# A change to a kernel

A Trainium2 kernel in Tile. Each change is traced through the code before it is run; then its result is given, and at the end why.

## The inputs

From the reference program:

~~~python
kernel_name = 'mk_xattn_ffn_d4_seqx_r8_09b288'
~~~

The reference program's inputs, by name, type and shape:

~~~text
x: float32 [4, 256, 256]
ctx_1024: float32 [4, 512, 128]
mask_BxS2_bf1: bool [4, 512]
L0_xattn_Wq: float32 [256, 256]
L0_xattn_bq: float32 [256]
L0_xattn_Wk: float32 [128, 256]
L0_xattn_bk: float32 [256]
L0_xattn_Wv: float32 [128, 256]
L0_xattn_bv: float32 [256]
L0_xattn_Wkv_dca: float32 [128, 512]
L0_xattn_bkv_dca: float32 [512]
L0_xattn_qn_w: float32 [16]
L0_xattn_qn_b: float32 [16]
L0_xattn_kn_w: float32 [16]
L0_xattn_kn_b: float32 [16]
L0_xattn_kn_dca_w: float32 [16]
L0_xattn_kn_dca_b: float32 [16]
L0_xattn_Wo: float32 [256, 256]
L0_xattn_bo: float32 [256]
L0_ffn_w_gate: float32 [256, 1024]
L0_ffn_w_up: float32 [256, 1024]
L0_ffn_w_down: float32 [1024, 256]
L1_xattn_Wq: float32 [256, 2048]
L1_xattn_Wk: float32 [128, 2048]
L1_xattn_Wv: float32 [128, 2048]
L1_xattn_Wo: float32 [2048, 256]
L1_xattn_gq: float32 [128]
L1_xattn_gk: float32 [128]
L1_ffn_in_gamma: float32 [256]
L1_ffn_in_beta: float32 [256]
L1_ffn_agg_w: float32 [256, 256]
L1_ffn_agg_b: float32 [256]
L1_ffn_pn_gamma: float32 [256]
L1_ffn_pn_beta: float32 [256]
L1_ffn_d1_w: float32 [256, 1024]
L1_ffn_d1_b: float32 [1024]
L1_ffn_d2_w: float32 [1024, 256]
L1_ffn_d2_b: float32 [256]
L1_ffn_bc_w: float32 [256, 256]
L1_ffn_bc_b: float32 [256]
L1_ffn_gate_w: float32 [256, 256]
L1_ffn_gate_b: float32 [256]
L1_ffn_out_gamma: float32 [256]
L1_ffn_out_beta: float32 [256]
L2_xattn_Wq: float32 [256, 2048]
L2_xattn_Wk: float32 [128, 1024]
L2_xattn_Wv: float32 [128, 1024]
L2_xattn_Wo: float32 [2048, 256]
L2_ffn_gate_w: float32 [64, 256]
L2_ffn_experts_w1: float32 [64, 176, 256]
L2_ffn_experts_w2: float32 [64, 256, 176]
L2_ffn_shared_gate_up: float32 [704, 256]
L2_ffn_shared_down: float32 [256, 352]
L3_xattn_Wq: float32 [256, 2048]
L3_xattn_Wk: float32 [128, 1024]
L3_xattn_Wv: float32 [128, 1024]
L3_xattn_Wo: float32 [2048, 256]
L3_ffn_gate_w: float32 [256, 32]
L3_ffn_w_gate: float32 [32, 256, 96]
L3_ffn_w_up: float32 [32, 256, 96]
L3_ffn_w_down: float32 [32, 96, 256]
~~~

## The kernel

This version passes the check below. Parts that the changes do not touch are left out, as marked.

~~~python
import math
from contextlib import ExitStack
import concourse.bass as bass
import concourse.tile as tile
from concourse import mybir
from concourse.masks import make_identity, make_upper_triangular
from concourse._compat import with_exitstack
F32 = mybir.dt.float32
U8 = mybir.dt.uint8
AF = mybir.ActivationFunctionType
ALU = mybir.AluOpType
AX = mybir.AxisListType
PSUM = bass.MemoryType.PSUM
DRAM = bass.MemoryType.DRAM
P = 128
B, S, D = 4, 256, 256
T = B * S
NT = T // P
NK = D // P
S2, DC = 512, 128
NKT = S2 // P
H = 16
CH = 512
NCH = T // CH
NEG = -1.0e30
LAYERS = ("a0", "f0", "a1", "f1", "a2", "f2", "a3", "f3")
def row(v, n):
    return v.unsqueeze(0).to_broadcast([n, v.shape[0]])
class Model:
    def __init__(self, ctx: ExitStack, tc: tile.TileContext, aps, out):
        self.tc, self.nc, self.aps, self.out = tc, tc.nc, aps, out
# ... lines 32 to 38 stand in the diff
        self.dram = pool("dram", 1, space=DRAM)
        self.n_copies = 0
        self.ident = self.const.tile([P, P], F32, name="ident")
        make_identity(nc, self.ident)
        self.half = self.const.tile([P, H], F32, name="half")
        nc.gpsimd.memset(self.half, -0.5)
        self.x = []
        for i in range(NT):
            x = self.const.tile([P, D], F32, name=f"x{i}")
            nc.sync.dma_start(x, aps["x"][i * P : (i + 1) * P, :])
# ... lines 49 to 62 stand in the diff
    def copy(self, out, in_):
        self.n_copies += 1
        if self.n_copies % 2:
            self.nc.scalar.copy(out, in_)
        else:
            self.nc.vector.tensor_copy(out, in_)
    def matmuls(self, out, pairs):
        last = len(pairs) - 1
        for n, (lhsT, rhs) in enumerate(pairs):
            self.nc.tensor.matmul(out, lhsT, rhs, start=n == 0, stop=n == last)
    def rsqrt(self, out, var, scale, eps, name):
        n = var.shape[-1]
        p = var.shape[0]
        t = self.stats.tile([P, H], F32, tag="rs", name=f"rs_{name}")
        self.nc.vector.tensor_scalar(t[:p, :n], var, scale, eps, ALU.mult, ALU.add)
        self.nc.gpsimd.tensor_tensor(out, t[:p, :n], self.half[:p, :n], ALU.pow)
    def normalize(self, out, x, eps, name):
        nc, p = self.nc, x.shape[0]
        st = self.stats.tile([P, 6], F32, tag="bn", name=f"bn_{name}")
        mv = self.stats.tile([P, 2], F32, tag="mv", name=f"mv_{name}")
        r = self.stats.tile([P, 1], F32, tag="rstd", name=f"rstd_{name}")
        nc.vector.bn_stats(st[:p], x)
        nc.vector.bn_aggr(mv[:p], st[:p])
        self.rsqrt(r[:p], mv[:p, 1:2], 1.0, eps, name)
        nc.vector.tensor_scalar(out, x, mv[:p, 0:1], r[:p], ALU.subtract, ALU.mult)
    def transposed(self, out, blocks, name):
        ps = self.held(f"tp_{name}")
        w = blocks[0].shape[0]
        for n, block in enumerate(blocks):
            self.nc.tensor.transpose(ps[:, n * w : (n + 1) * w], block, self.ident[:w, :w])
        self.copy(out, ps[:, : len(blocks) * w].rearrange("p (n w) -> p n w", w=w))
# ... lines 94 to 100 stand in the diff
                    xn = self.acts.tile([P, D], F32, tag="xn", name=f"xn_{tag}_{n}", bufs=3)
                else:
                    xn = keep.tile([P, D], F32, tag="xn_kept", name=f"xn_{tag}_{n}", bufs=NT)
                    self.kept.append(xn)
                self.normalize(xn, self.x[n], 1e-5, f"{tag}_{n}")
                self.transposed(
                    xT[:, :, i * P : (i + 1) * P],
                    [xn[:, k * P : (k + 1) * P] for k in range(NK)],
                    f"{tag}_{n}",
                )
            xnT.append(xT)
        return xnT
    def tokens(self, xnT, k, at, n):
        c, at = divmod(at, CH)
        return xnT[c][:, k, at : at + n]
    def add_to_x(self, i, ps):
        self.nc.vector.tensor_tensor(self.x[i], self.x[i], ps, ALU.add)
    def a0(self):
        nc, aps, tc = self.nc, self.aps, self.tc
        HD, DCA = 16, 16
        MAIN = S2 - DCA
        G = 4
        NG = H // G
# ... lines 124 to 138 stand in the diff
                nc.sync.dma_start(wo[32 * j : 32 * j + HD], wo_src[j])
            bq = self.load(cp.tile([P, D], F32, name="bq"), row(aps["L0_xattn_bq"], P))
            bo = self.load(cp.tile([P, D], F32, name="bo"), row(aps["L0_xattn_bo"], P))
            bkv = cp.tile([P, 2, D], F32, name="bkv")
            nc.sync.dma_start(bkv[:, 0, :], row(aps["L0_xattn_bk"], P))
            nc.sync.dma_start(bkv[:, 1, :], row(aps["L0_xattn_bv"], P))
            cut = MAIN - (NKT - 1) * P
            bkv3 = cp.tile([P, H, 2, HD], F32, name="bkv3")
            nc.sync.dma_start(
                bkv3[:cut].rearrange("p (t h) a d -> p t (h a d)", t=2)[:, 0], row(aps["L0_xattn_bk"], cut)
            )
# ... lines 150 to 152 left out
            bdca = aps["L0_xattn_bkv_dca"].rearrange("(t h d) -> t h d", t=2, h=H)
            for t in range(2):
                nc.sync.dma_start(bkv3[cut:, :, t, :], bdca[t].unsqueeze(0).to_broadcast([P - cut, H, HD]))
            affine = cp.tile([P, 6], F32, name="affine")
            nc.gpsimd.memset(affine, 0.0)
            for n, name in enumerate(("qn_w", "qn_b", "kn_w", "kn_b", "kn_dca_w", "kn_dca_b")):
                for j in range(G):
                    nc.sync.dma_start(affine[32 * j : 32 * j + HD, n : n + 1], aps[f"L0_xattn_{name}"].unsqueeze(1))
            q_affine = cp.tile([P, 2], F32, name="q_affine")
            nc.vector.tensor_scalar_mul(q_affine, affine[:, 0:2], SCALE)
            ctx3 = cp.tile([P, 2, B, P], F32, name="ctx3")
            nc.gpsimd.memset(ctx3, 0.0)
            nc.gpsimd.tensor_copy(ctx3[:, 0, :, :cut], self.ctxT[:, :, MAIN - cut : MAIN])
            nc.gpsimd.tensor_copy(ctx3[:, 1, :, cut:], self.ctxT[:, :, MAIN:])
            def head_norm(out, t, name):
                mean = p.tile([P, H], F32, tag="hmean", name=f"hm_{name}")
                nc.vector.tensor_reduce(mean, t, AX.X, ALU.add)
                nc.vector.tensor_scalar_mul(mean, mean, 1.0 / HD)
                cen = p.tile([P, H, HD], F32, tag="hcen", name=f"hc_{name}")
                nc.vector.tensor_tensor(cen, t, mean.unsqueeze(2).to_broadcast([P, H, HD]), ALU.subtract)
                sq = p.tile([P, H, HD], F32, tag="hsq", name=f"hs_{name}")
                nc.scalar.activation(sq, cen, AF.Square)
                var = p.tile([P, H], F32, tag="hvar", name=f"hv_{name}")
                nc.vector.tensor_reduce(var, sq, AX.X, ALU.add)
                r = p.tile([P, H], F32, tag="hr", name=f"hr_{name}")
# ... lines 178 to 196 left out
            xnT = self.normed("a0")
            def prepare(b):
                nonlocal n_pads
                qT = p.tile([P, NG, S], F32, tag="qT", name=f"qT_{b}")
                for i in range(S // P):
# ... lines 202 to 209 left out
                    nc.scalar.activation(
                        qT[:, :, i * P : (i + 1) * P], to_heads(pad, name), AF.Identity,
                        bias=q_affine[:, 1:2], scale=q_affine[:, 0:1],
                    )
                kT = p.tile([P, NG, S2], F32, tag="kT", name=f"kT_{b}")
                v = vs[b % 2]
                for kt in range(NKT):
# ... lines 217 to 226 left out
                    bias = bkv.rearrange("p t n -> p (t n)") if kt < NKT - 1 else bkv3.rearrange("p h t d -> p (h t d)")
# ... lines 228 to 234 left out
                    nc.scalar.activation(
                        kT[:, :, kt * P : kt * P + end], heads[:, :, :end], AF.Identity,
                        bias=affine[:, 3:4], scale=affine[:, 2:3],
                    )
                    if end < P:
                        nc.scalar.activation(
                            kT[:, :, kt * P + end : (kt + 1) * P], heads[:, :, end:], AF.Identity,
                            bias=affine[:, 5:6], scale=affine[:, 4:5],
# ... lines 243 to 250 left out
            prepared = prepare(0)
            for b in range(B):
                qT, kT, v = prepared
                cT = p.tile([P, NG, S], F32, tag="cT", name=f"cT_{b}", bufs=1)
                units = [(h, i) for h in range(H) for i in range(S // P)]
                weights, pending = {}, []
                def finish(h, i, pr):
                    if i == 0:
                        weights[h] = p.tile([P, NKT, S], F32, tag="PT", name=f"PT_{b}_{h}")
                    self.transposed(
                        weights[h][:, :, i * P : (i + 1) * P],
                        [pr[:, kt * P : (kt + 1) * P] for kt in range(NKT)], f"a0p_{b}_{h}_{i}",
                    )
                    if i == S // P - 1:
                        g, j = divmod(h, G)
                        if j == 0:
                            weights["out"] = self.held(f"pv_a0_{b}_{g}")
                        po = weights["out"]
                        self.matmuls(
                            po[32 * j : 32 * j + 32, :S], [(v[:, kt, h, :], weights[h][:, kt, :]) for kt in range(NKT)]
                        )
                        if j == G - 1:
                            self.copy(cT[:, g, :], po[:, :S])
                for h, i in units:
# ... lines 275 to 277 left out
                    if b + 1 < B and (h, i) == (H // 2, 0):
                        prepared = prepare(b + 1)
# ... lines 280 to 287 left out
    def softmax(self, p, ps, name, parts, mask=None, valid=None):
        nc = self.nc
        pr = p.tile([P, S2], F32, tag="probs", name=f"pr_{name}", bufs=4)
        st = self.stats.tile([P, 3, len(parts)], F32, tag=f"sm{len(parts)}", name=f"sm_{name}")
# ... lines 292 to 307 left out
    def attend(self, p, tag, b, heads, share, qT, kT, v, outT, mask=None, valid=None):
        NI = S // P
        pending, weights = [], {}
        def finish(n, h, i, pr):
            m = n % share
            if m == 0 and i == 0:
                weights[0] = p.tile([P, NKT, share * S], F32, tag="PT", name=f"PT_{tag}_{b}_{h}")
            wT, at = weights[0], m * S + i * P
            self.transposed(
                wT[:, :, at : at + P], [pr[:, kt * P : (kt + 1) * P] for kt in range(NKT)], f"{tag}p_{b}_{h}_{i}"
            )
            if m == share - 1 and i == NI - 1:
                po = self.held(f"pv_{tag}_{b}_{h}")
                self.matmuls(po[:, : share * S], [(v(h, kt), wT[:, kt, :]) for kt in range(NKT)])
                self.copy(
                    outT[:, h + 1 - share : h + 1, :], po[:, : share * S].rearrange("p (h t) -> p h t", h=share)
                )
        for n, h in enumerate(heads):
            for i in range(NI):
                ps = self.work(f"sc_{tag}_{b}_{h}_{i}")
                self.matmuls(ps, [(qT(h)[:, i * P : (i + 1) * P], kT(h))])
                pending.append((n, h, i, self.softmax(p, ps, f"{tag}_{b}_{h}_{i}", [(0, S2)], mask, valid)))
                if len(pending) > 3:
                    finish(*pending.pop(0))
        for unit in pending:
            finish(*unit)
    def project_out(self, tag, b, outT, wo):
        for i in range(S // P):
            ps = self.work(f"o_{tag}_{b}_{i}")
            self.matmuls(ps[:, :D], [(outT[:, h, i * P : (i + 1) * P], wo[:, h, :]) for h in range(H)])
            self.add_to_x(b * (S // P) + i, ps[:, :D])
    def f0(self):
        nc, aps, tc = self.nc, self.aps, self.tc
        I = 1024
        NI = I // P
        Q = I // 4
        wg = self.load(self.w8([P, NK, I], "f0wg"), aps["L0_ffn_w_gate"].rearrange("(k p) n -> p k n", p=P))
        wu = self.load(self.w8([P, NK, I], "f0wu"), aps["L0_ffn_w_up"].rearrange("(k p) n -> p k n", p=P))
        wd = self.load(self.w8([P, NI, D], "f0wd"), aps["L0_ffn_w_down"].rearrange("(k p) n -> p k n", p=P))
        with tc.tile_pool(name="f0", bufs=2) as p:
            xnT = self.normed("f0")
            def hidden(i):
                h = p.tile([P, I], F32, tag="h", name=f"h_{i}")
                for n in range(I // 512):
                    cols = slice(n * 512, (n + 1) * 512)
# ... lines 353 to 368 left out
                add, sub = ALU.add, ALU.subtract
                sums = (
                    ((0, 1), (0, 2), add, (0, 3), add),
                    ((1, 2), (1, 3), add, (0, 1), sub),
                    ((2, 3), (0, 2), sub, (1, 2), sub),
                    ((0, 3), (1, 3), add, (2, 3), add),
# ... lines 375 to 377 left out
                for m, (one, two, op1, three, op2) in enumerate(sums):
# ... lines 379 to 381 left out
                    nc.vector.scalar_tensor_tensor(hq[:, m, :], total[:, m, :], bound, hq[:, m, :], op, ALU.mult)
                return h
            def down(i, h):
                hT = p.tile([P, NI, P], F32, tag="hT", name=f"hT_{i}")
                for n in range(0, NI, 4):
# ... lines 387 to 389 left out
                ps = self.held(f"d_{i}")
                self.matmuls(ps[:, :D], [(hT[:, n, :], wd[:, n, :]) for n in range(NI)])
                self.add_to_x(i, ps[:, :D])
            before = None
            for i in range(NT):
                h = hidden(i)
                if before is not None:
                    down(i - 1, before)
                before = h
            down(NT - 1, before)
    def a1(self):
        nc, aps, tc = self.nc, self.aps, self.tc
# ... lines 402 to 414 stand in the diff
            nc.vector.tensor_scalar_mul(g[:, 0:1], g[:, 0:1], 1.0 / math.sqrt(HD))
            xnT = self.normed("a1")
            def head_rms(ps, outT, gain, name):
                sq = p.tile([P, HG * HD], F32, tag="sq", name=f"sq_{name}")
                nc.scalar.activation(sq, ps, AF.Square)
                ss = self.stats.tile([P, HG], F32, tag="ss", name=f"ss_{name}")
                nc.vector.tensor_reduce(ss, sq.rearrange("p (h d) -> p h d", h=HG), AX.X, ALU.add)
                r = self.stats.tile([P, HG], F32, tag="rr", name=f"rr_{name}")
                self.rsqrt(r, ss, 1.0 / HD, EPS, name)
                n = p.tile([P, HG, HD], F32, tag="nrm", name=f"nrm_{name}")
                nc.vector.tensor_tensor(
                    n, ps.rearrange("p (h d) -> p h d", h=HG), r.unsqueeze(2).to_broadcast([P, HG, HD]), ALU.mult
                )
                pt = self.held(f"t_{name}")
                for h in range(HG):
                    nc.tensor.transpose(pt[:, h * P : (h + 1) * P], n[:, h, :], self.ident)
                nc.scalar.mul(outT, pt.rearrange("p (h t) -> p h t", h=HG), gain)
            def prepare(b, hg):
                cols = slice(hg * HG * HD, (hg + 1) * HG * HD)
                qT = p.tile([P, HG, S], F32, tag="qT", name=f"qT1_{b}_{hg}")
                kT = p.tile([P, HG, S2], F32, tag="kT", name=f"kT1_{b}_{hg}")
                v = p.tile([P, NKT, HG * HD], F32, tag="v", name=f"v1_{b}_{hg}")
                for i in range(S // P):
                    name = f"a1q_{b}_{hg}_{i}"
                    ps = self.work(f"ps_{name}")
                    self.matmuls(ps, [(self.tokens(xnT, k, b * S + i * P, P), wq[:, k, cols]) for k in range(NK)])
                    head_rms(ps, qT[:, :, i * P : (i + 1) * P], g[:, 0:1], name)
                for kt in range(NKT):
                    name = f"a1k_{b}_{hg}_{kt}"
                    at = slice(kt * P, (kt + 1) * P)
                    ps = self.work(f"ps_{name}")
                    self.matmuls(ps, [(self.ctxT[:, b, at], wk[:, cols])])
                    head_rms(ps, kT[:, :, at], g[:, 1:2], name)
                    pv = self.work(f"pv_{name}")
                    self.matmuls(pv, [(self.ctxT[:, b, at], wv[:, cols])])
                    self.copy(v[:, kt, :], pv)
                return qT, kT, v
            groups = [(b, hg) for b in range(B) for hg in range(H // HG)]
            prepared = prepare(*groups[0])
            for n, (b, hg) in enumerate(groups):
                qT, kT, v = prepared
                if n + 1 < len(groups):
                    prepared = prepare(*groups[n + 1])
                if hg == 0:
                    outT = p.tile([P, H, S], F32, tag="outT", name=f"outT1_{b}", bufs=1)
                h0 = hg * HG
                self.attend(
                    p, "a1", b, range(h0, h0 + HG), 1,
                    lambda h: qT[:, h - h0, :], lambda h: kT[:, h - h0, :],
                    lambda h, kt: v[:, kt, (h - h0) * HD : (h - h0 + 1) * HD], outT,
# ... lines 465 to 507 stand in the diff
                mask = p.tile([P, S2], F32, tag="mask", name=f"mask_{tag}_{b}")
                nc.vector.tensor_copy(mask, m8)
                valid = p.tile([P, 1], F32, tag="valid", name=f"valid_{tag}_{b}")
# ... lines 511 to 538 stand in the diff
        self.gqa("a3", "L3")
    def f1(self):
        nc, aps, tc = self.nc, self.aps, self.tc
        HID, STEPS = 1024, 4
        NH = HID // P
        EPS = 1e-6
        w = self.w8([P, 3, NK, D], "f1w")
        for n, name in enumerate(("agg", "bc", "gate")):
            nc.sync.dma_start(w[:, n], aps[f"L1_ffn_{name}_w"].rearrange("(k p) n -> p k n", p=P))
        d1 = self.load(self.w8([P, NK, HID], "f1d1"), aps["L1_ffn_d1_w"].rearrange("(k p) n -> p k n", p=P))
        d2 = self.load(self.w8([P, NH, D], "f1d2"), aps["L1_ffn_d2_w"].rearrange("(k p) n -> p k n", p=P))
        with tc.tile_pool(name="f1c", bufs=1) as cp, tc.tile_pool(name="f1", bufs=2) as p:
            rows = {}
            for name in ("in_gamma", "in_beta", "agg_b", "pn_gamma", "pn_beta", "d2_b"):
                rows[name] = self.load(cp.tile([B, D], F32, name=name), row(aps[f"L1_ffn_{name}"], B))
            for name in ("bc_b", "gate_b", "out_gamma", "out_beta"):
                rows[name] = self.load(cp.tile([P, D], F32, name=name), row(aps[f"L1_ffn_{name}"], P))
            d1b = self.load(cp.tile([P, NH], F32, name="d1b"), aps["L1_ffn_d1_b"].rearrange("(n p) -> p n", p=P))
            self.kept = []
            xnT = self.normed("f1", keep=cp)
            xn = self.kept
            last = cp.tile([B, D], F32, name="last")
            for b in range(B):
                nc.sync.dma_start(last[b : b + 1, :], xn[(b + 1) * (S // P) - 1][P - 1 : P, :])
            def layer_norm(out, x, gamma, beta, name):
                self.normalize(out, x, EPS, name)
                nc.vector.tensor_tensor(out, out, gamma, ALU.mult)
                nc.vector.tensor_tensor(out, out, beta, ALU.add)
            def columns(x, name):
                xT = p.tile([P, NK, B], F32, tag="xT", name=f"xT_{name}")
                self.transposed(xT, [x[:, k * P : (k + 1) * P] for k in range(NK)], name)
                return xT
            t = p.tile([B, D], F32, tag="t", name="t_in")
            layer_norm(t, last, rows["in_gamma"], rows["in_beta"], "f1in")
            tT = columns(t, "f1in")
            thought = cp.tile([B, D], F32, name="thought")
            ps = self.held("agg")
            self.matmuls(ps[:B, :D], [(tT[:, k, :], w[:, 0, k, :]) for k in range(NK)])
            nc.vector.tensor_tensor(thought, ps[:B, :D], rows["agg_b"], ALU.add)
# ... lines 578 to 617 left out
    def route(self, p, tag, xnT, w, E, K, capacity=None):
        nc = self.nc
        combT = p.tile([E, T], F32, name=f"{tag}combT", bufs=1)
        PAD = 8 - K
# ... lines 622 to 628 left out
        for i in range(NT):
# ... lines 630 to 632 left out
            st = self.stats.tile([P, 5], F32, tag="route", name=f"st_{name}")
            pr = p.tile([P, E + PAD], F32, tag="pr", name=f"pr_{name}")
# ... lines 635 to 642 left out
            left = p.tile([P, E + PAD], F32, tag="left", name=f"left_{name}")
# ... lines 644 to 674 left out
    def accumulate(self, tag, jobs):
        nc = self.nc
        acc = [[self.held(f"acc_{tag}_{c}_{f}") for f in range(NK)] for c in range(NCH)]
        pending, n = [], [0] * NCH
# ... lines 679 to 684 left out
        for job in jobs:
            hidden, wd = job()
# ... lines 687 to 690 left out
        for unit in pending:
            down(*unit)
        return acc
    def add_features(self, p, tag, acc):
        for c in range(NCH):
            y = []
            for f in range(NK):
                t = p.tile([P, CH], F32, tag="y", name=f"y_{tag}_{c}_{f}")
                self.copy(t, acc[c][f])
                y.append(t)
            for i in range(CH // P):
                pt = self.work(f"yt_{tag}_{c}_{i}")
                for f in range(NK):
                    self.nc.tensor.transpose(pt[:, f * P : (f + 1) * P], y[f][:, i * P : (i + 1) * P], self.ident)
                self.add_to_x(c * (CH // P) + i, pt[:, :D])
    def f2(self):
        nc, aps, tc = self.nc, self.aps, self.tc
        E, I, K = 64, 176, 6
        SH = 2 * I
        GR = 8
        NJ = E * I // P
        sgu = self.w8([P, NK, 2 * SH], "f2sgu")
        self.load(sgu, aps["L2_sguT"].rearrange("(k p) n -> p k n", p=P))
        ns = -(-SH // P)
        sd = self.w8([P, ns, D], "f2sd")
# ... lines 716 to 718 left out
        w1 = aps["L2_w1T"].rearrange("(k p) n -> p k n", p=P)
        w2 = aps["L2_w2T"].rearrange("(j p) n -> p j n", p=P)
        with tc.tile_pool(name="f2", bufs=2) as p:
            gw = p.tile([P, NK, E], F32, name="f2gw", bufs=1)
            self.load(gw, aps["L2_gwT"].rearrange("(k p) n -> p k n", p=P))
            xnT = self.normed("f2")
            comb = self.route(p, "f2", xnT, gw, E, K)
            def shared(n):
                m = min(P, SH - n * P)
                def hidden(c):
                    pg, pu = self.work(f"sg_{n}_{c}"), self.work(f"su_{n}_{c}")
                    for ps, at in ((pg, n * P), (pu, SH + n * P)):
                        self.matmuls(ps[:m], [(sgu[:, k, at : at + m], xnT[c][:, k, :]) for k in range(NK)])
                    g = p.tile([P, CH], F32, tag="g", name=f"sgs_{n}_{c}", bufs=3)
                    nc.scalar.activation(g[:m], pg[:m], AF.Silu)
                    h = p.tile([P, CH], F32, tag="h", name=f"sh_{n}_{c}", bufs=3)
                    nc.vector.tensor_tensor(h[:m], pu[:m], g[:m], ALU.mult)
                    return h[:m]
                return lambda: (hidden, sd[:m, n, :])
            loaded = {}
# ... lines 739 to 746 stand in the diff
                    def hidden(c):
                        ps = self.work(f"e_{j}_{c}")
                        self.matmuls(ps, [(w1j[:, k, at : at + P], xnT[c][:, k, :]) for k in range(NK)])
                        g = p.tile([P, CH], F32, tag="g", name=f"g_{j}_{c}", bufs=3)
                        nc.scalar.activation(g, ps, AF.Silu)
                        h = p.tile([P, CH], F32, tag="h", name=f"h_{j}_{c}", bufs=3)
                        nc.vector.tensor_tensor(h, g, cb[:, c * CH : (c + 1) * CH], ALU.mult)
                        return h
                    return hidden, w2j[:, j % GR, :]
                return job
            acc = self.accumulate("f2", [shared(n) for n in range(ns)] + [routed(j) for j in range(NJ)])
            self.add_features(p, "f2", acc)
    def f3(self):
        nc, aps, tc = self.nc, self.aps, self.tc
        E, I, K = 32, 96, 8
        CAP = 2 * (T * K // E)
        GR = 8
        NJ = E * I // P
        wg = aps["L3_wgT"].rearrange("(k p) n -> p k n", p=P)
        wu = aps["L3_wuT"].rearrange("(k p) n -> p k n", p=P)
        wd = aps["L3_wd"].rearrange("(j p) n -> p j n", p=P)
        with tc.tile_pool(name="f3", bufs=2) as p:
            gw = p.tile([P, NK, E], F32, name="f3gw", bufs=1)
            self.load(gw, aps["L3_ffn_gate_w"].rearrange("(k p) n -> p k n", p=P))
            xnT = self.normed("f3")
            comb = self.route(p, "f3", xnT, gw, E, K, CAP)
            loaded = {}
            def routed(j):
# ... lines 775 to 783 stand in the diff
                    def hidden(c):
                        pg, pu = self.work(f"g3_{j}_{c}"), self.work(f"u3_{j}_{c}")
                        for ps, w in ((pg, wgj), (pu, wuj)):
                            self.matmuls(ps, [(w[:, k, at : at + P], xnT[c][:, k, :]) for k in range(NK)])
                        g = p.tile([P, CH], F32, tag="g", name=f"gs3_{j}_{c}", bufs=3)
                        nc.scalar.activation(g, pg, AF.Silu)
                        nc.gpsimd.tensor_tensor(g, g, cb[:, c * CH : (c + 1) * CH], ALU.mult)
                        h = p.tile([P, CH], F32, tag="h", name=f"h3_{j}_{c}", bufs=3)
                        nc.vector.tensor_tensor(h, pu, g, ALU.mult)
                        return h
                    return hidden, wdj[:, j % GR, :]
# ... lines 795 to 801 left out
def kernel_body(ctx: ExitStack, tc: tile.TileContext, aps, out, layers=LAYERS):
    model = Model(ctx, tc, aps, out)
    for layer in layers:
        getattr(model, layer)()
# ... lines 806 to 833 left out
def kernel(**inputs):
# ... lines 835 to 839 left out
    arrays, aps = {}, {}
    for name, a in _laid_out(inputs).items():
        arrays[f"in_{name}_dram"] = a
        aps[name] = nc.dram_tensor(
# ... lines 844 to 850 left out
~~~

## The check

Each version is built for the chip and then run in the instruction-level simulator with its race detector on. The run must end, and the outputs must be finite and agree with the reference within bounds. A version can fail by a data race, a semaphore race, a deadlock, NaN or inf, wrong values, a read of memory that it has not written, or a refusal by the build. The simulator fills memory that was never written with NaN and refuses most reads of bytes that still belong to an earlier tile. Tile gives a tile its slot at its first write; tiles of one tag take their slots in the order in which the code first writes them, while other ready work may be reordered; a deadlock over slots is found when the kernel is built.

## Change 1, to the kernel above

~~~diff
--- before.py
+++ after.py
@@ -32,7 +32,7 @@
         nc = self.nc
         pool = lambda name, bufs, **kw: ctx.enter_context(tc.tile_pool(name=name, bufs=bufs, **kw))
         self.const = pool("const", 1)
-        self.weights = pool("weights", 5)
+        self.weights = pool("weights", 3)
         self.stats = pool("stats", 4)
         self.acts = pool("acts", 4)
         self.psum = pool("psum", 4, space=PSUM)
@@ -49,14 +49,17 @@
             self.x.append(x)
         self.ctxT = self.const.tile([P, B, S2], F32, name="ctxT")
         nc.sync.dma_start(self.ctxT, aps["ctxT"].rearrange("d (b s) -> d b s", b=B))
+        self.ctx_rows = self.dram.tile([B, S2, DC], F32, name="ctx_rows")
+        for b in range(B):
+            rows = self.w8([P, NKT, DC], f"ctx_rows_{b}")
+            self.transposed(rows, [self.ctxT[:, b, kt * P : (kt + 1) * P] for kt in range(NKT)], f"ctx_{b}")
+            nc.sync.dma_start(self.ctx_rows[b].rearrange("(k p) d -> p k d", p=P), rows)
     def work(self, name):
         return self.psum.tile([P, 512], F32, tag="work", name=name)
     def held(self, name):
         return self.psum.tile([P, 512], F32, tag="held", name=name)
     def w8(self, shape, name):
         return self.weights.tile(shape, F32, tag="w8", name=name)
-    def w16(self, shape, name):
-        return self.weights.tile(shape, F32, tag="w16", name=name, bufs=2)
     def load(self, t, src):
         self.nc.sync.dma_start(t, src)
         return t
@@ -94,7 +97,7 @@
     def normed(self, tag, keep=None):
         xnT = []
         for c in range(NCH):
-            xT = self.acts.tile([P, NK, CH], F32, tag="xnT", name=f"xnT_{tag}_{c}")
+            xT = self.acts.tile([P, NK, CH], F32, tag="xnT", name=f"xnT_{tag}_{c}", bufs=2)
             for i in range(CH // P):
                 n = c * (CH // P) + i
                 if keep is None:
@@ -124,15 +127,15 @@
         SCALE = HD**-0.5
         EPS = 1e-6
         with tc.tile_pool(name="a0c", bufs=1) as cp, tc.tile_pool(name="a0", bufs=2) as p:
-            wq = self.load(self.w8([P, NK, D], "a0wq"), aps["L0_xattn_Wq"].rearrange("(k p) n -> p k n", p=P))
-            wkv = self.w8([P, 2, D], "a0wkv")
+            wq = self.load(cp.tile([P, NK, D], F32, name="a0wq"), aps["L0_xattn_Wq"].rearrange("(k p) n -> p k n", p=P))
+            wkv = cp.tile([P, 2, D], F32, name="a0wkv")
             nc.sync.dma_start(wkv[:, 0, :], aps["L0_xattn_Wk"])
             nc.sync.dma_start(wkv[:, 1, :], aps["L0_xattn_Wv"])
-            wdca = self.w8([P, H, 2, HD], "a0wdca")
+            wdca = cp.tile([P, H, 2, HD], F32, name="a0wdca")
             dca = aps["L0_xattn_Wkv_dca"].rearrange("c (t h d) -> c t h d", t=2, h=H)
             for t in range(2):
                 nc.sync.dma_start(wdca[:, :, t, :], dca[:, t])
-            wo = self.w8([P, NG, D], "a0wo")
+            wo = cp.tile([P, NG, D], F32, name="a0wo")
             nc.gpsimd.memset(wo, 0.0)
             wo_src = aps["L0_xattn_Wo"].rearrange("(g j d) n -> j d g n", g=NG, j=G)
             for j in range(G):
@@ -402,13 +405,13 @@
         HD = 128
         HG = 4
         EPS = 1e-5
-        wq = self.w16([P, NK, H * HD], "a1wq")
         wk, wv = self.w8([P, H * HD], "a1wk"), self.w8([P, H * HD], "a1wv")
-        self.load(wq, aps["L1_xattn_Wq"].rearrange("(k p) n -> p k n", p=P))
         self.load(wk, aps["L1_xattn_Wk"])
         self.load(wv, aps["L1_xattn_Wv"])
-        wo = self.load(self.w16([P, H, D], "a1wo"), aps["L1_xattn_Wo"].rearrange("(h p) n -> p h n", p=P))
         with tc.tile_pool(name="a1c", bufs=1) as cp, tc.tile_pool(name="a1", bufs=2) as p:
+            wq = cp.tile([P, NK, H * HD], F32, name="a1wq")
+            self.load(wq, aps["L1_xattn_Wq"].rearrange("(k p) n -> p k n", p=P))
+            wo = self.load(cp.tile([P, H, D], F32, name="a1wo"), aps["L1_xattn_Wo"].rearrange("(h p) n -> p h n", p=P))
             g = cp.tile([P, 2], F32, name="gqk")
             nc.sync.dma_start(g[:, 0:1], aps["L1_xattn_gq"].unsqueeze(1))
             nc.sync.dma_start(g[:, 1:2], aps["L1_xattn_gk"].unsqueeze(1))
@@ -465,43 +468,54 @@
                 )
                 if hg == H // HG - 1:
                     self.project_out("a1", b, outT, wo)
+    def weight_products(self, tag, layer, wqk, wvo):
+        nc, aps, tc = self.nc, self.aps, self.tc
+        HD, KV = 128, 8
+        SHARE = H // KV
+        with tc.tile_pool(name=f"{tag}st", bufs=2) as st:
+            for name, half in (("k", 0), ("v", 1)):
+                w = self.load(st.tile([P, KV * HD], F32, tag="w", name=f"{tag}w{name}"), aps[f"{layer}_xattn_W{name}"])
+                wT = st.tile([P, KV, DC], F32, tag="w", name=f"{tag}w{name}T")
+                for n in range(0, KV, 4):
+                    self.transposed(wT[:, n : n + 4, :], [w[:, m * HD : (m + 1) * HD] for m in range(n, n + 4)],
+                                    f"{tag}w{name}_{n}")
+                if half == 0:
+                    wq_src = aps[f"{layer}_xattn_Wq"].rearrange("(k p) n -> p k n", p=P)
+                    for hk in range(0, KV, 2):
+                        wq = self.load(st.tile([P, NK, 2 * SHARE * HD], F32, tag="wq", name=f"{tag}wq_{hk}"),
+                                       wq_src[:, :, hk * SHARE * HD : (hk + 2) * SHARE * HD])
+                        wqT = st.tile([P, NK, 2 * SHARE, P], F32, tag="wq", name=f"{tag}wqT_{hk}")
+                        for k in range(NK):
+                            self.transposed(wqT[:, k], [wq[:, k, m * HD : (m + 1) * HD] for m in range(2 * SHARE)],
+                                            f"{tag}wq_{hk}_{k}")
+                            ps = self.work(f"{tag}wqk_{hk}_{k}")
+                            for m in range(2 * SHARE):
+                                self.matmuls(ps[:, m * DC : (m + 1) * DC], [(wqT[:, k, m, :], wT[:, hk + m // SHARE, :])])
+                            nc.scalar.mul(
+                                wqk[:, k, hk * SHARE : (hk + 2) * SHARE, :],
+                                ps.rearrange("p (h d) -> p h d", d=DC), 1.0 / math.sqrt(HD),
+                            )
+                else:
+                    wo_src = aps[f"{layer}_xattn_Wo"].rearrange("(h p) n -> p h n", p=P)
+                    for hk in range(0, KV, 2):
+                        wo = self.load(st.tile([P, 2 * SHARE, D], F32, tag="wo", name=f"{tag}wo_{hk}"),
+                                       wo_src[:, hk * SHARE : (hk + 2) * SHARE, :])
+                        for m in range(2):
+                            h0 = (hk + m) * SHARE
+                            ps = self.work(f"{tag}wvo_{hk}_{m}")
+                            self.matmuls(ps, [(wT[:, hk + m, :], wo[:, m * SHARE : (m + 1) * SHARE, :])])
+                            self.copy(wvo[:, h0 : h0 + SHARE, :], ps.rearrange("p (h n) -> p h n", n=D))
     def gqa(self, tag, layer):
         nc, aps, tc = self.nc, self.aps, self.tc
         HD, KV = 128, 8
         SHARE = H // KV
-        VG = 4
-        wq = self.w16([P, NK, H * HD], f"{tag}wq")
-        wk, wv = self.w8([P, KV * HD], f"{tag}wk"), self.w8([P, KV * HD], f"{tag}wv")
-        self.load(wq, aps[f"{layer}_xattn_Wq"].rearrange("(k p) n -> p k n", p=P))
-        self.load(wk, aps[f"{layer}_xattn_Wk"])
-        self.load(wv, aps[f"{layer}_xattn_Wv"])
-        wo = self.w16([P, H, D], f"{tag}wo")
-        self.load(wo, aps[f"{layer}_xattn_Wo"].rearrange("(h p) n -> p h n", p=P))
-        with tc.tile_pool(name=tag, bufs=2) as p:
+        NI = S // P
+        with tc.tile_pool(name=f"{tag}w", bufs=1) as wp, ExitStack() as later:
+            wqk = wp.tile([P, NK, H, DC], F32, name=f"{tag}wqk")
+            wvo = wp.tile([P, H, D], F32, name=f"{tag}wvo")
+            self.weight_products(tag, layer, wqk, wvo)
+            p = later.enter_context(tc.tile_pool(name=tag, bufs=2))
             xnT = self.normed(tag)
-            def prepare(b, hk):
-                qT = p.tile([P, SHARE, S], F32, tag="qT", name=f"qT_{tag}_{b}_{hk}")
-                ps = self.work(f"q_{tag}_{b}_{hk}")
-                for m in range(SHARE):
-                    cols = slice((hk * SHARE + m) * HD, (hk * SHARE + m + 1) * HD)
-                    self.matmuls(
-                        ps[:, m * S : (m + 1) * S],
-                        [(wq[:, k, cols], self.tokens(xnT, k, b * S, S)) for k in range(NK)],
-                    )
-                nc.scalar.mul(qT, ps.rearrange("p (m t) -> p m t", m=SHARE), 1.0 / math.sqrt(HD))
-                kT = p.tile([P, S2], F32, tag="kT", name=f"kT_{tag}_{b}_{hk}")
-                ps = self.work(f"k_{tag}_{b}_{hk}")
-                self.matmuls(ps, [(wk[:, hk * HD : (hk + 1) * HD], self.ctxT[:, b, :])])
-                self.copy(kT, ps)
-                return qT, kT
-            def values(b, hv):
-                v = p.tile([P, NKT, VG * HD], F32, tag="v", name=f"v_{tag}_{b}_{hv}")
-                for kt in range(NKT):
-                    ps = self.work(f"v_{tag}_{b}_{hv}_{kt}")
-                    at = slice(kt * P, (kt + 1) * P)
-                    self.matmuls(ps, [(self.ctxT[:, b, at], wv[:, hv * VG * HD : (hv + 1) * VG * HD])])
-                    self.copy(v[:, kt, :], ps)
-                return v
             def masks(b):
                 m8 = p.tile([P, S2], U8, tag="m8", name=f"m8_{tag}_{b}")
                 nc.sync.dma_start(m8, aps["mask"][b : b + 1, :].to_broadcast([P, S2]))
@@ -511,28 +525,85 @@
                 nc.vector.tensor_reduce(valid, mask, AX.X, ALU.max)
                 nc.vector.tensor_scalar(mask, mask, 1.0, -NEG, ALU.subtract, ALU.mult)
                 return mask, valid
-            groups = [(b, hk) for b in range(B) for hk in range(KV)]
-            prepared = prepare(*groups[0]), values(0, 0), masks(0)
-            for n, (b, hk) in enumerate(groups):
-                (qT, kT), v, (mask, valid) = prepared
-                if n + 1 < len(groups):
-                    nb, nhk = groups[n + 1]
-                    prepared = (
-                        prepare(nb, nhk),
-                        values(nb, nhk // VG) if nhk % VG == 0 else v,
-                        masks(nb) if nhk == 0 else (mask, valid),
+            def queries(b, h, qT):
+                ps = self.work(f"q_{tag}_{b}_{h}")
+                for m in range(2):
+                    self.matmuls(
+                        ps[:, m * S : (m + 1) * S],
+                        [(wqk[:, k, h + m, :], self.tokens(xnT, k, b * S, S)) for k in range(NK)],
                     )
-                if hk == 0:
-                    outT = p.tile([P, H, S], F32, tag="outT", name=f"outT_{tag}_{b}", bufs=1)
-                h0 = hk * SHARE
-                at = (hk % VG) * HD
-                self.attend(
-                    p, tag, b, range(h0, h0 + SHARE), SHARE,
-                    lambda h: qT[:, h - h0, :], lambda h: kT,
-                    lambda h, kt: v[:, kt, at : at + HD], outT, mask, valid,
-                )
-                if hk == KV - 1:
-                    self.project_out(tag, b, outT, wo)
+                qT[h] = p.tile([P, 2, S], F32, tag="qT", name=f"qT_{tag}_{b}_{h}", bufs=10)
+                nc.scalar.copy(qT[h], ps.rearrange("p (m t) -> p m t", m=2))
+            def context(b):
+                c = p.tile([P, S2 // 32, DC], F32, tag="ctx", name=f"ctx_{tag}_{b}")
+                for a in range(4):
+                    nc.sync.dma_start(c[32 * a : 32 * a + 32], self.ctx_rows[b].rearrange("(c j) d -> j c d", j=32))
+                return c
+            NB = S2 // 32
+            class Sums:
+                def __init__(me, b, i, prT, ctx):
+                    me.b, me.i, me.prT, me.ctx, me.at, me.out = b, i, prT, ctx, 0, 0
+                def step(me, n):
+                    if me.at == 0:
+                        me.ps = [self.held(f"pv_{tag}_{me.b}_{me.i}_{a}") for a in range(4)]
+                    for c in range(me.at, me.at + n):
+                        for a in range(4):
+                            r = slice(32 * a, 32 * a + 32)
+                            nc.tensor.matmul(me.ps[a], me.ctx[r, c, :], me.prT[r, c], start=c == 0, stop=c == NB - 1)
+                    me.at += n
+                    if me.at == NB:
+                        me.oT = p.tile([P, H, P], F32, tag="oT", name=f"oT_{tag}_{me.b}_{me.i}", bufs=1)
+                        for a in range(4):
+                            nc.scalar.copy(me.oT[:, :, 32 * a : 32 * a + 32], me.ps[a].rearrange("p (h t) -> p h t", h=H))
+                def project(me, n):
+                    if me.out == 0:
+                        me.po = self.work(f"o_{tag}_{me.b}_{me.i}")
+                    for h in range(me.out, me.out + n):
+                        nc.tensor.matmul(me.po[:, :D], me.oT[:, h, :], wvo[:, h, :], start=h == 0, stop=h == H - 1)
+                    me.out += n
+                    if me.out == H:
+                        self.add_to_x(me.b * NI + me.i, me.po[:, :D])
+            def finish(pr, st, valid, prT, h):
+                nc.vector.reciprocal(st[:, 2:3], st[:, 1:2])
+                nc.vector.tensor_scalar(pr, pr, st[:, 2:3], valid, ALU.mult, ALU.mult)
+                nc.vector.transpose(prT[:, :, h, :], pr)
+            qT = {}
+            for h in range(0, H, 2):
+                queries(0, h, qT)
+            ctx, (mask, valid) = context(0), masks(0)
+            pending, summing, projecting = [], None, None
+            for b in range(B):
+                for i in range(NI):
+                    prT = p.tile([P, NB, H, 32], F32, tag="prT", name=f"prT_{tag}_{b}_{i}")
+                    if i == 0 and b + 1 < B:
+                        qT_next, ctx_next, mask_next = {}, context(b + 1), masks(b + 1)
+                    for h in range(H):
+                        ps = self.work(f"sc_{tag}_{b}_{i}_{h}")
+                        self.matmuls(ps, [(qT[h - h % 2][:, h % 2, i * P : (i + 1) * P], self.ctxT[:, b, :])])
+                        pr = p.tile([P, S2], F32, tag="probs", name=f"pr_{tag}_{b}_{i}_{h}", bufs=4)
+                        st = self.stats.tile([P, 3], F32, tag="sm1", name=f"sm_{tag}_{b}_{i}_{h}")
+                        nc.vector.tensor_tensor_reduce(
+                            pr, ps, mask, -1.0, -3 * NEG, ALU.add, ALU.min, accum_out=st[:, 0:1]
+                        )
+                        nc.scalar.activation(pr, pr, AF.Exp, bias=st[:, 0:1], scale=-1.0, accum_out=st[:, 1:2])
+                        pending.append((pr, st, valid, prT, h))
+                        if len(pending) > 2:
+                            finish(*pending.pop(0))
+                        if i == 1 and b + 1 < B and h % 2 == 1:
+                            queries(b + 1, h - 1, qT_next)
+                        if h % 2 == 1 and summing is not None and h >= 3:
+                            summing.step(2 if h < 15 else 4)
+                        if projecting is not None and h < 8:
+                            projecting.project(2)
+                    projecting, summing = summing, Sums(b, i, prT, ctx)
+                if b + 1 < B:
+                    qT, ctx, (mask, valid) = qT_next, ctx_next, mask_next
+            for unit in pending:
+                finish(*unit)
+            if projecting is not None:
+                projecting.project(H)
+            summing.step(NB)
+            summing.project(H)
     def a2(self):
         self.gqa("a2", "L2")
     def a3(self):
@@ -739,8 +810,8 @@
             def routed(j):
                 def job():
                     if j % GR == 0:
-                        loaded["w1"] = self.load(self.w8([P, NK, GR * P], f"f2w1_{j}"), w1[:, :, j * P : (j + GR) * P])
-                        loaded["w2"] = self.load(self.w8([P, GR, D], f"f2w2_{j}"), w2[:, j : j + GR, :])
+                        loaded["w1"] = self.load(p.tile([P, NK, GR * P], F32, tag="w1", name=f"f2w1_{j}"), w1[:, :, j * P : (j + GR) * P])
+                        loaded["w2"] = self.load(p.tile([P, GR, D], F32, tag="w2", name=f"f2w2_{j}"), w2[:, j : j + GR, :])
                     w1j, w2j = loaded["w1"], loaded["w2"]
                     at = (j % GR) * P
                     cb = self.spread_rows(p, "f2", comb, j * P, I)
@@ -775,9 +846,9 @@
                 def job():
                     if j % GR == 0:
                         cols = slice(j * P, (j + GR) * P)
-                        loaded["g"] = self.load(self.w8([P, NK, GR * P], f"f3wg_{j}"), wg[:, :, cols])
-                        loaded["u"] = self.load(self.w8([P, NK, GR * P], f"f3wu_{j}"), wu[:, :, cols])
-                        loaded["d"] = self.load(self.w8([P, GR, D], f"f3wd_{j}"), wd[:, j : j + GR, :])
+                        loaded["g"] = self.load(p.tile([P, NK, GR * P], F32, tag="wg", name=f"f3wg_{j}"), wg[:, :, cols])
+                        loaded["u"] = self.load(p.tile([P, NK, GR * P], F32, tag="wu", name=f"f3wu_{j}"), wu[:, :, cols])
+                        loaded["d"] = self.load(p.tile([P, GR, D], F32, tag="wd", name=f"f3wd_{j}"), wd[:, j : j + GR, :])
                     wgj, wuj, wdj = loaded["g"], loaded["u"], loaded["d"]
                     at = (j % GR) * P
                     cb = self.spread_rows(p, "f3", comb, j * P, I)
~~~

### Trace

1. Hunks in order.
- Pool `weights`: 5 to 3 slots, tag w8.
- `__init__`: DRAM tile `ctx_rows` [4,512,128]; four w8 tiles `rows`, filled by `transposed` through a held bank; `w16` removed.
- `normed`: tag xnT gets `bufs=2`.
- a0: wq, wkv, wdca, wo move from w8 to `cp`.
- a1: wq, wo move from w16 to `cp`.
- New `weight_products`: tags w, wq, wo (2 slots each), work and held banks, writes `wqk`, `wvo`.
- `gqa` head: pool `{tag}w`; prepare and values removed.
- `gqa` body: tags qT (10), ctx (2), prT (2), oT (1), probs (4), sm1 (4), work (4), held (4); row-tiled matmuls; `nc.vector.transpose`.
- f2, f3: expert weights move to pool `p`, 2 slots per tag.

2. Are three w8 slots enough? The four `rows` tiles are each written, stored by DMA and freed in turn. f0 holds wg, wu, wd; a1 holds wk, wv; f1 holds w, d1, d2; f2 holds sgu, sd. No layer holds more than three. xnT: `NCH` = 1024/512 = 2 tiles per layer, and their readers belong to that layer only, so two slots close it. In f2 and f3 a group's expert weights take one of two slots per tag while the previous group drains.

3. `weight_products`, tag w. Order of first writes: wk, wkT, wv, wvT. wv needs wk's slot, freed after the two transposes into wkT. wvT needs wkT's slot, freed after the hk=6 matmuls, which need neither wv nor wvT. Tag wq: wq_0, wqT_0, then wq_2 takes wq_0's slot after the k=1 transposes, wqT_2 takes wqT_0's after its matmuls. No cycle. The four matmuls into one work bank are each a single `start`/`stop` group on separate columns, so clearing written-bits harms nothing.

4. Algebra. `wqT[:, k, m, :]` is [hd, d], `wT[:, hk + m // SHARE, :]` is [hd, dc]; the product is [d, dc] for head 2hk+m with kv head hk+m//2, matching h//2. For hk=6, m=3: head 15, kv 7. `wvo`: lhsT [hd, dc], rhs [hd, 2×256] = 512 columns, one bank. Scores use `qT` [dc, tokens] against `ctxT` [dc, keys]. Consistent.

5. Layout of the sum. The Trainium skill, "VectorE: DVE Perf Modes", states that the VectorE transpose works on 32×32 blocks only. So `prT[32a+j, c, h, t]` = pr[token 32a+t, key 32c+j]. `context` loads `c[32a+j, c, d]` = ctx_rows[key 32c+j, d] for each a; `ctx_rows` is written in `__init__`. The matmul gives `ps[a]` [d, (h t)], 512 columns. The Trainium skill, "PSUM — Partial Sum Buffer", warns that different row tiles may not write one bank at once; `me.ps` is four separate held tiles, one per a, which closes this. Steps at h = 3,5,7,9,11,13 of 2 plus 4 at h=15 give 16 = `NB`. Two `finish` calls stay pending at each unit's end and run at h=0 and h=1 of the next, before `h >= 3`. Each carries its own `valid` and `prT`.

6. SBUF in `gqa`, KiB per partition. const: ident 0.5, eight x 8, ctxT 8, about 16.6. weights 3×8 = 24. acts: xnT 2×4, xn 3×1 = 11. wp: 16+16 = 32. p: prT 16×16×32×4 B = 32 KiB ×2 = 64, ctx 2×8 = 16, qT 10×2 = 20, probs 8, oT 8, mask 4, m8 1 = 121. Sum about 205; stats tags add 1 to 2 KiB depending on padding and on tags in lines left out. The usable figure is about 208 KiB. In bytes: 16960 + 24576 + 11264 + 32768 + 123904 = 209472 plus valid and stats, against about 212,800, a margin of about 3,300 bytes. It appears to fit; the stats total cannot be formed exactly.

7. Timeline of `projecting, summing`. Unit u = 2b+i. After unit 0: summing = S0. Unit 1: S0 steps, oT0 written at h=15. Unit 2: S0 projects at h=0..7, S1 steps from h=3, oT1 written at h=15. oT has one slot: oT0's last read is at h=7 of unit 2, before oT1's write at h=15. At the end: S5 projects in unit 7, S6 sums in unit 7, then `projecting.project(H)` for S6, `summing.step(NB)`, `summing.project(H)` for S7. All eight are added to x. Held banks: S0's four are freed by the copies at h=15 of unit 1; S1 writes at h=3 of unit 2.

8. prT, two slots. prT0 is read through h=15 of unit 1. prT2 is first written by `finish` at h=2 of unit 2. S0's matmuls need nothing from unit 2, so the slot frees. prT1 is read in unit 2, prT3 written in unit 3. Closed.

9. ctx, two slots. ctx(0) first, ctx(1) at unit 0, ctx(2) at the start of unit 2. ctx(0) is read by S1, whose steps sit inside unit 2, from h=3 to h=15. The DMA for ctx(2) therefore waits for S1's last matmul. Does S1 depend on that DMA? S1 needs prT1 (finishes at h=0,1 of unit 2), held banks and ctx(0). None reads ctx(2), first read by S4 in unit 5. `masks(2)` is written after `context(2)` in code, under other tags; it is needed in unit 4. Ready work may be reordered, so the scheduler places the DMA once the slot is free, and unit 2 issues no other sync DMA that S1 needs. No cycle. mask(2) takes mask(0)'s slot, last read in unit 1; valid(0) is last read at h=1 of unit 2, in work that does not need valid(2).

10. qT, ten slots. Batch 0 holds eight. In unit 1, `queries(1, h-1)` at h=1 and h=3 take slots nine and ten. At h=5 the third needs qT[0] of batch 0, last read by the score at h=1 of that unit. At h=15 the eighth needs qT[10], last read at h=11. Closed.

11. work, four banks. `po` lives from h=0 to h=7 of a unit; three banks rotate for scores and queries. Each score bank is freed by its `tensor_tensor_reduce`, which needs a probs slot: pending holds two plus the current one, three of four, and sm1 likewise. `po` has its bank alone, so no other `start` clears its bits. `add_to_x` alters x after `normed` has read it.

12. New operands. `tensor_tensor_reduce(pr, ps, mask, ...)` has one PSUM input; it gives −(s+mask) with its minimum, initial 3e30, finite in fp32. Exp with scale −1 and that bias gives s+mask−max. A fully masked row sums to 512 and is zeroed by `valid`. Both pointer scalars are fp32. The original softmax lines are left out. On a strided 3-D output of `nc.vector.transpose` the Trainium skill does not say; fp32 matmuls from partition 96 use a start the tile rule lists (0/32/64/96).

13. No printed line leads to a certain failure. Remaining risks, in order: refusal over SBUF space (step 6) or the transpose operand form, then a slot cycle on ctx. The riskiest new access is the row-tiled matmul into PSUM, closed by `me.ps = [self.held(...) for a in range(4)]`. The forecast is a pass.

Verdict before the run: it passes the check (chance of passing: 62 in 100).

### Result

The version passed the check.

## Why change 1 passed

A near version was refused by the build:

~~~text
ValueError: Not enough space for pool "a2" with 173.0625 kb per partition, max_allocated=0 in MemoryType.SB. There was 96.03125 kb per partition left
  Pool allocated at kernel.py:479
  line 916, in kernel: kernel_body(tc, aps, out)
~~~

From that version to this one (the hunks that bear on the fault; 7 others are left out):

~~~diff
--- before.py
+++ after.py
@@ -33,5 +33,5 @@
         pool = lambda name, bufs, **kw: ctx.enter_context(tc.tile_pool(name=name, bufs=bufs, **kw))
         self.const = pool("const", 1)
-        self.weights = pool("weights", 5)
+        self.weights = pool("weights", 3)
         self.stats = pool("stats", 4)
         self.acts = pool("acts", 4)
@@ -50,10 +50,9 @@
         self.ctxT = self.const.tile([P, B, S2], F32, name="ctxT")
         nc.sync.dma_start(self.ctxT, aps["ctxT"].rearrange("d (b s) -> d b s", b=B))
-        ctx_rows = self.dram.tile([B, S2, DC], F32, name="ctx_rows")
+        self.ctx_rows = self.dram.tile([B, S2, DC], F32, name="ctx_rows")
         for b in range(B):
-            rows = self.acts.tile([P, NKT, DC], F32, tag="xn", name=f"ctx_rows_{b}", bufs=3)
+            rows = self.w8([P, NKT, DC], f"ctx_rows_{b}")
             self.transposed(rows, [self.ctxT[:, b, kt * P : (kt + 1) * P] for kt in range(NKT)], f"ctx_{b}")
-            nc.sync.dma_start(ctx_rows[b].rearrange("(k p) d -> p k d", p=P), rows)
-        self.ctx_rows = ctx_rows
+            nc.sync.dma_start(self.ctx_rows[b].rearrange("(k p) d -> p k d", p=P), rows)
     def work(self, name):
         return self.psum.tile([P, 512], F32, tag="work", name=name)
@@ -62,6 +61,4 @@
     def w8(self, shape, name):
         return self.weights.tile(shape, F32, tag="w8", name=name)
-    def w16(self, shape, name):
-        return self.weights.tile(shape, F32, tag="w16", name=name, bufs=2)
     def load(self, t, src):
         self.nc.sync.dma_start(t, src)
@@ -101,5 +98,5 @@
         xnT = []
         for c in range(NCH):
-            xT = self.acts.tile([P, NK, CH], F32, tag="xnT", name=f"xnT_{tag}_{c}")
+            xT = self.acts.tile([P, NK, CH], F32, tag="xnT", name=f"xnT_{tag}_{c}", bufs=2)
             for i in range(CH // P):
                 n = c * (CH // P) + i
@@ -409,11 +406,11 @@
         HG = 4
         EPS = 1e-5
-        wq = self.w16([P, NK, H * HD], "a1wq")
         wk, wv = self.w8([P, H * HD], "a1wk"), self.w8([P, H * HD], "a1wv")
-        self.load(wq, aps["L1_xattn_Wq"].rearrange("(k p) n -> p k n", p=P))
         self.load(wk, aps["L1_xattn_Wk"])
         self.load(wv, aps["L1_xattn_Wv"])
-        wo = self.load(self.w16([P, H, D], "a1wo"), aps["L1_xattn_Wo"].rearrange("(h p) n -> p h n", p=P))
         with tc.tile_pool(name="a1c", bufs=1) as cp, tc.tile_pool(name="a1", bufs=2) as p:
+            wq = cp.tile([P, NK, H * HD], F32, name="a1wq")
+            self.load(wq, aps["L1_xattn_Wq"].rearrange("(k p) n -> p k n", p=P))
+            wo = self.load(cp.tile([P, H, D], F32, name="a1wo"), aps["L1_xattn_Wo"].rearrange("(h p) n -> p h n", p=P))
             g = cp.tile([P, 2], F32, name="gqk")
             nc.sync.dma_start(g[:, 0:1], aps["L1_xattn_gq"].unsqueeze(1))
@@ -472,15 +469,12 @@
                 if hg == H // HG - 1:
                     self.project_out("a1", b, outT, wo)
-    def gqa(self, tag, layer):
+    def weight_products(self, tag, layer, wqk, wvo):
         nc, aps, tc = self.nc, self.aps, self.tc
         HD, KV = 128, 8
         SHARE = H // KV
-        NI = S // P
-        with tc.tile_pool(name=tag, bufs=2) as p:
-            wqk = p.tile([P, NK, H, DC], F32, name=f"{tag}wqk", bufs=1)
-            wvo = p.tile([P, H, D], F32, name=f"{tag}wvo", bufs=1)
+        with tc.tile_pool(name=f"{tag}st", bufs=2) as st:
             for name, half in (("k", 0), ("v", 1)):
-                w = self.load(self.w8([P, KV * HD], f"{tag}w{name}"), aps[f"{layer}_xattn_W{name}"])
-                wT = self.w8([P, KV, DC], f"{tag}w{name}T")
+                w = self.load(st.tile([P, KV * HD], F32, tag="w", name=f"{tag}w{name}"), aps[f"{layer}_xattn_W{name}"])
+                wT = st.tile([P, KV, DC], F32, tag="w", name=f"{tag}w{name}T")
                 for n in range(0, KV, 4):
                     self.transposed(wT[:, n : n + 4, :], [w[:, m * HD : (m + 1) * HD] for m in range(n, n + 4)],
@@ -512,4 +506,14 @@
                             self.matmuls(ps, [(wT[:, hk + m, :], wo[:, m * SHARE : (m + 1) * SHARE, :])])
                             self.copy(wvo[:, h0 : h0 + SHARE, :], ps.rearrange("p (h n) -> p h n", n=D))
+    def gqa(self, tag, layer):
+        nc, aps, tc = self.nc, self.aps, self.tc
+        HD, KV = 128, 8
+        SHARE = H // KV
+        NI = S // P
+        with tc.tile_pool(name=f"{tag}w", bufs=1) as wp, ExitStack() as later:
+            wqk = wp.tile([P, NK, H, DC], F32, name=f"{tag}wqk")
+            wvo = wp.tile([P, H, D], F32, name=f"{tag}wvo")
+            self.weight_products(tag, layer, wqk, wvo)
+            p = later.enter_context(tc.tile_pool(name=tag, bufs=2))
             xnT = self.normed(tag)
             def masks(b):
@@ -529,5 +533,6 @@
                         [(wqk[:, k, h + m, :], self.tokens(xnT, k, b * S, S)) for k in range(NK)],
                     )
-                nc.scalar.copy(qT[:, h : h + 2, :], ps.rearrange("p (m t) -> p m t", m=2))
+                qT[h] = p.tile([P, 2, S], F32, tag="qT", name=f"qT_{tag}_{b}_{h}", bufs=10)
+                nc.scalar.copy(qT[h], ps.rearrange("p (m t) -> p m t", m=2))
             def context(b):
                 c = p.tile([P, S2 // 32, DC], F32, tag="ctx", name=f"ctx_{tag}_{b}")
@@ -548,5 +553,5 @@
                     me.at += n
                     if me.at == NB:
-                        me.oT = p.tile([P, H, P], F32, tag="oT", name=f"oT_{tag}_{me.b}_{me.i}")
+                        me.oT = p.tile([P, H, P], F32, tag="oT", name=f"oT_{tag}_{me.b}_{me.i}", bufs=1)
                         for a in range(4):
                             nc.scalar.copy(me.oT[:, :, 32 * a : 32 * a + 32], me.ps[a].rearrange("p (h t) -> p h t", h=H))
@@ -563,7 +568,5 @@
                 nc.vector.tensor_scalar(pr, pr, st[:, 2:3], valid, ALU.mult, ALU.mult)
                 nc.vector.transpose(prT[:, :, h, :], pr)
-            def new_queries(b):
-                return p.tile([P, H, S], F32, tag="qT", name=f"qT_{tag}_{b}")
-            qT = new_queries(0)
+            qT = {}
             for h in range(0, H, 2):
                 queries(0, h, qT)
~~~

The tightest place is SBUF space in `gqa`. The deciding rule comes from the message: the build refuses a pool larger than what the open pools leave.

The near version's pool "a2" recounts exactly, in KiB per partition: `wqk` 16, `wvo` 16, prT 64, ctx 16, qT 2×16, oT 2×8, probs 8, mask 4, m8 1, valid 0.0625. The total is 173.0625, against 96.03125 left.

This version frees 59 KiB in the long-lived pools:
- `pool("weights", 3)` frees 16.
- Removing `w16` frees 32, with a1's `wq` and `wo` moved to `cp`.
- `bufs=2` on xnT frees 8.
- `rows = self.w8(...)` shrinks the three xn slots from 2 KiB to 1 and frees 3.

That leaves 155.03125.

Demand falls by 20. qT becomes ten tiles of 2 KiB (`bufs=10`), 20 instead of 32, and oT gets `bufs=1`, 8 instead of 16. Moving `wqk` and `wvo` to `wp` saves nothing by itself; it lets the 24 KiB staging pool of `weight_products` close before `p` opens, so that pool does not count here. The need is 32 + 121.0625 = 153.0625, a margin of 2016 bytes.

The smallest saving is 3 KiB, so undoing any one would likely bring the refusal back (not run). The single oT slot forms no cycle: inside the loop oT is last read at `h < 8`, and the next is written at h=15; at the end `projecting.project(H)` comes before `summing.step(NB)`.

The trace in hindsight. Step 6 decided it. Its sum of 209472 bytes is right, and the near version's message confirms its per-tag sizes.

Step 6 rested on the approximate 208 KiB limit and a guessed stats total. The message, with the savings counted above, puts the margin at 2016 bytes, inside the roughly 3,300 left before valid and stats. Step 2's "No layer holds more than three" rested on left-out lines, and step 12 could not compare the new softmax with the original, whose lines are left out.

The pass settles the doubts on space, on the strided `nc.vector.transpose` output and on a ctx slot cycle, for the build and simulator. The row-tiled matmuls on a chip are not run.

To carry over. When a change adds large per-layer tiles and cuts `bufs` elsewhere, add up in bytes every pool open at that layer, with each tag at its largest tile times its slot count, including tags that only other layers use. Then check each reduced tag's last read against its next first write.
